# A change to a kernel

A Trainium2 kernel in raw Bass. Each change is traced through the code before it is run; then its result is given, and at the end why.

## The inputs

The reference program's inputs, by name, type and shape:

~~~text
x: float32 [8, 512, 256]
ctx_512: float32 [8, 1601, 128]
g_xattn: float32 [1]
g_ffn: float32 [1]
L0_xattn_Wk: float32 [256, 256]
L0_xattn_bk: float32 [256]
L0_xattn_Wq: float32 [256, 256]
L0_xattn_bq: float32 [256]
L0_xattn_Wv: float32 [256, 256]
L0_xattn_bv: float32 [256]
L0_xattn_Wck: float32 [128, 256]
L0_xattn_bck: float32 [256]
L0_xattn_Wcq: float32 [256, 256]
L0_xattn_bcq: float32 [256]
L0_xattn_Wcv: float32 [128, 256]
L0_xattn_bcv: float32 [256]
L0_xattn_Wp: float32 [256, 256]
L0_xattn_bp: float32 [256]
L0_ffn_router_W: float32 [2, 256, 6]
L0_ffn_router_b: float32 [2, 6]
L0_ffn_gate_bias: float32 [2, 6]
L0_ffn_exp_Wup: float32 [6, 256, 256]
L0_ffn_exp_bup: float32 [6, 256]
L0_ffn_exp_Wg: float32 [6, 256, 256]
L0_ffn_exp_bg: float32 [6, 256]
L0_ffn_exp_Wdown: float32 [6, 256, 256]
L0_ffn_exp_bdown: float32 [6, 256]
L0_ffn_share_Wup: float32 [256, 512]
L0_ffn_share_bup: float32 [512]
L0_ffn_share_Wg: float32 [256, 256]
L0_ffn_share_bg: float32 [256]
L0_ffn_share_Wdown: float32 [256, 256]
L0_ffn_share_bdown: float32 [256]
L0_ffn_norm_w: float32 [2, 256]
~~~

## The kernel

This version passes the check below. Parts that the changes do not touch are left out, as marked.

~~~python
from contextlib import ExitStack
import numpy as np
import concourse.bass as bass
import concourse.mybir as mybir
from concourse.alu_op_type import AluOpType as ALU
ACT = mybir.ActivationFunctionType
AX = mybir.AxisListType
F32, F32R, BF16 = mybir.dt.float32, mybir.dt.float32r, mybir.dt.bfloat16
P = 128
B, T, C = 8, 512, 256
H, D = 16, 16
TC, CC = 1601, 128
KC = C // P
QT = T // P
G = 4
NG = H // G
NI = B * NG
GC = G * D
NK = T + TC
CTXT = -(-TC // P)
NKT = QT + CTXT
LASTK = TC - (CTXT - 1) * P
TCE = TC + TC % 2
SCALE = 1.0 / float(np.sqrt(D))
# ... lines 25 to 30 left out
KROWS = D * len(QPART)
NKE = NK + NK % 2
# ... lines 33 to 36 left out
class Res:
# ... lines 38 to 43 left out
    def sem(self, name):
        s = self.ctx.enter_context(self.nc.semaphore(self.prefix + name))
        self.sems.append(s)
        return s
# ... lines 48 to 57 left out
    def carrier(self, eng):
        if id(eng) not in self.spare:
            self.spare[id(eng)] = self.sem(f"spare{len(self.spare)}")
# ... lines 61 to 65 left out
def stage_project(nc, a, QS, KS, VS, idf):
    with ExitStack() as ctx:
        r_ = Res(nc, ctx, "pj_")
# ... lines 69 to 86 left out
        s_w, s_wH, s_wL = r_.sem("w"), r_.sem("wH"), r_.sem("wL")
        s_x, s_c = r_.sem("x"), r_.sem("c")
        s_cst, s_ln, s_var, s_rstd, s_xn = (r_.sem(n) for n in ("cst", "ln", "var", "rstd", "xn"))
        s_T, s_xH, s_xL = r_.sem("T"), r_.sem("xH"), r_.sem("xL")
        s_ctxH, s_ctxL = r_.sem("ctxH"), r_.sem("ctxL")
        s_out, s_h, s_fin = (r_.sem(n) for n in ("out", "h", "fin"))
        s_wr = {n: r_.sem("wr_" + n) for n in ("q0", "q1", "k0", "k1", "c0", "c1", "v")}
# ... lines 94 to 117 left out
        with nc.Block() as block:
# ... lines 119 to 162 left out
            def _(pool):
                pool.memset(expo[:, :], -0.5).then_inc(s_cst, 1)
                pool.memset(ctxr[:, TC:TCE], 0.0).then_inc(s_cst, 1)
                pool.memset(vbuf[:, :, NKT - 1, :], 0.0).then_inc(s_cst, 1)
                def power(n):
                    pool.wait_ge(s_cst, 4)
# ... lines 169 to 173 left out
            def _(dve):
                dve.wait_ge(s_cst, 4)
# ... lines 176 to 244 left out
            def _(act):
# ... lines 246 to 255 left out
                def ctx_high(n):
                    act.wait_ge(s_c, 16 * (n + 1) + 1)
                    act.wait_ge(s_cst, 4)
# ... lines 259 to 274 left out
                    if more:
                        ctx_high(b + 1)
                x_high(0)
                ctx_high(0)
                with act.Fori(0, B - 1) as b:
                    body(b, True)
                body(B - 1, False)
            @block.tensor
            def _(pe):
                def transpose_x(n):
                    pe.wait_ge(s_xn, QT * (n + 1) + 1)
                    pe.wait_ge(s_xL, KC * n + 1)
                    for c in range(KC):
                        for t in range(QT):
                            ins = pe.transpose(tps[c][:, t * P:(t + 1) * P], xn[:, t, c * P:(c + 1) * P], idf[:, :])
                        ins.then_inc(s_T, 1)
                def body(b, more):
                    for k, o in enumerate(outs):
                        if k == NSELF and more:
                            transpose_x(b + 1)
                        bank = acc[k % NBANK]
                        if k == 0:
                            pe.wait_ge(s_xL, KC * (b + 1) + 1)
                        if k == NSELF:
                            pe.wait_ge(s_ctxL, b + 2)
                        prev = k - NBANK if k >= NBANK else max(i for i in range(NO) if i % NBANK == k) - NO
                        pe.wait_ge(s_fin, NO * (b + 1) + prev + 2)
                        if o[0] in "qk":
                            w, cg = o[1], o[2]
                            for c in range(KC):
                                cols = slice(cg * P, (cg + 1) * P)
                                ins = mm3(pe, bank[:, :], wH[:, w, c, cols], wL[:, w, c, cols], xH[:, c, :], xL[:, c, :],
                                          c == 0, c == KC - 1)
                        elif o[0] == "vs":
                            for i in range(2):
                                tok = slice((o[1] + i) * P, (o[1] + i + 1) * P)
                                for c in range(KC):
                                    ins = mm3(pe, bank[:, i * C:(i + 1) * C], xH[:, c, tok], xL[:, c, tok],
                                              wH[:, 3, c, :], wL[:, 3, c, :], c == 0, c == KC - 1)
                        elif o[0] == "c":
                            cols = slice(o[2] * P, (o[2] + 1) * P)
                            at, n = o[1], o[4]
                            ins = mm3(pe, bank[:, 0:n], cH[:, 0, cols], cL[:, 0, cols], ctxH[:, at:at + n],
                                      ctxL[:, at:at + n], True, True)
                        else:
                            for i in range(2):
                                tt = o[1] + i
                                if tt >= CTXT:
                                    continue
                                rows = LASTK if tt == CTXT - 1 else P
                                tok = slice(tt * P, tt * P + rows)
                                ins = mm3(pe, bank[0:rows, i * C:(i + 1) * C], ctxH[:, tok], ctxL[:, tok],
                                          cH[:, 1, :], cL[:, 1, :], True, True)
                        ins.then_inc(s_out, 1)
                pe.wait_ge(s_wL, 7)
                transpose_x(0)
                with pe.Fori(0, B - 1) as b:
                    body(b, True)
                body(B - 1, False)
def stage_attend(nc, QS, KS, VS, YS, XS, idf, idm, mqm):
    with ExitStack() as ctx:
        r_ = Res(nc, ctx, "at_")
        NU, NP, NB = 3, 3, 3
        K = [r_.sb(f"K{u}", [P, 2, NKE], F32R) for u in range(NU)]
        Q = [r_.sb(f"Q{u}", [P, 2, 2, T], F32R) for u in range(NU)]
        vraw = [r_.sb(f"vraw{u}", [P, NKT, GC]) for u in range(2)]
        V = [r_.sb(f"V{u}", [P, NKT, G, 2 * D]) for u in range(2)]
        Pt = [r_.sb(f"P{u}", [P, G, T]) for u in range(NP)]
        zero = r_.sb("zero", [64 - KROWS, 2, 2, T])
        part = r_.sb("part", [P, 2, 2, QT, 4])
        mx = r_.sb("mx", [P, 2, 2, 2, QT])
        sh = [r_.sb(f"sh{k}", [G * QT, 2, P], F32R) for k in range(2)]
        O = [r_.sb(f"O{k}", [P, T]) for k in range(2)]
        den = r_.sb("den", [P, 2, QT, G])
        yk = [r_.sb(f"y{k}", [P, QT, G, D]) for k in range(2)]
        ysum = [r_.sb(f"ysum{u}", [P, QT, GC]) for u in range(2)]
        ST = [r_.ps(f"ST{i}", [P, T]) for i in range(NB)]
        R = [r_.ps(f"R{i}", [P, 2, T]) for i in range(2)]
        OP = r_.ps("OP", [P, T])
        s_ld = [r_.sem(f"ld{u}") for u in range(NU)]
# ... lines 355 to 361 stand in the diff
        LAST = NKT - 1
        NST = NKT * G
        LOADS = 20
        XC = 402
        XOFF = [0, 400, 800, TC - XC]
        mtiles = [("x", p, q, c) for p in range(2) for q in range(QT) for c in range(4)]
        NMX = len(mtiles)
        mtiles += [("s", p, q) for p in range(2) for q in range(QT)]
        NM = len(mtiles)
        def key_tile(s):
            return QT + s if s < CTXT else s - CTXT
        def kind_of(s):
            return CROSS if s < CTXT else SELF
        def st_cols(s):
            return 0 if s < CTXT else key_tile(s) * P
        def st_rows(s):
            return LASTK if s == CTXT - 1 else P
        def halves(s):
            c0, mid = st_cols(s), T // 2
            if s < CTXT:
                return [(0, mid), (mid, T)]
            return [(mid, T), (c0, mid)] if c0 < mid else [(c0, T)]
        def item_events(n):
            nxt = n + 1 < NI
            ev, done = [], 0
            for s in range(NKT):
                for half in range(2):
                    if s < CTXT - 1:
                        upto = (2 * s + half + 1) * NMX // (2 * (CTXT - 1))
                    else:
                        upto = min(NM, NMX + 2 * (s - CTXT + 1) + half + 1)
                    ms = [("MAX", n + 1, m) for m in range(done, upto)] if nxt else []
                    done = upto
                    if s < LAST or nxt:
                        ev += [("ST", *((n, s + 1) if s < LAST else (n + 1, 0)), 2 * half + h) for h in range(2)]
                    if (s, half) == (CTXT - 1, 1) and nxt:
                        ev.append(("SHIFT", n + 1, CROSS))
                    ev += ms[:1]
                    if half == 0:
                        b = (n, s - 1) if s else (n - 1, LAST)
                        if b[0] >= 0:
                            ev.append(("AV", *b, halves(b[1])[-1]))
                    elif len(halves(s)) > 1:
                        ev.append(("AV", n, s, halves(s)[0]))
                    ev += ms[1:]
                    if (s, half) == (1, 0) and n:
                        ev.append(("OUT", n - 1, SELF))
                    if (s, half) == (2, 1):
                        ev.append(("SHIFT", n, SELF))
                    if (s, half) == (CTXT + 1, 0):
                        ev.append(("OUT", n, CROSS))
            return ev
        events = [("MAX", 0, m) for m in range(NMX)] + [("SHIFT", 0, CROSS)]
        events += [("MAX", 0, m) for m in range(NMX, NM)] + [("ST", 0, 0, h) for h in range(G)]
        for n in range(NI):
            events += item_events(n)
        events += [("AV", NI - 1, LAST, halves(LAST)[-1]), ("OUT", NI - 1, SELF)]
        av_done = {}
        for e in events:
            if e[0] == "AV":
                av_done["all"] = av_done[e[1:3]] = av_done.get("all", 0) + 1
        slot = {e: k for k, e in enumerate(x for x in events if x[0] in ("MAX", "SHIFT", "OUT"))}
        with nc.Block() as block:
            @block.sync
            def _(sp):
                def load(n):
                    u = n % NU
# ... lines 429 to 436 stand in the diff
                                         KS[KPART[r]].rearrange("(i p h d) c -> i h d p c", i=NI, p=2, h=2)[n, h]
                                         ).then_inc(s_ld[u], 16)
                            for kind in range(2):
                                q = QS[QPART[r]].rearrange("(i p h d) (k c) -> i h k d p c", i=NI, p=2, h=2, k=2)
                                sp.dma_start(Q[u][rows, kind].bitcast(F32), q[n, h, kind]).then_inc(s_ld[u], 16)
                    for h in range(2):
                        sp.dma_start(Q[u][64 * h + KROWS:64 * h + 64, :, :, :].bitcast(F32), zero[:, :, :, :]).then_inc(s_ld[u], 16)
                def load_values(n):
                    if n >= 2:
                        sp.wait_ge(s_v, n - 1)
                    sp.dma_start(vraw[n % 2][:, :, :], VS[n]).then_inc(s_vld[n % 2], 16)
                def shift_rows(n, kind):
                    sp.wait_ge(s_drain, slot["SHIFT", n, kind] + 1)
                    for h in range(2):
                        for r in range(2):
                            row = 64 * h + KROWS + r
                            sp.dma_start(Q[n % NU][row:row + 1, kind].bitcast(F32),
                                         sh[kind][2 * QT * h:2 * QT * (h + 1), r].bitcast(F32)).then_inc(s_shd[kind], 16)
# ... lines 455 to 463 stand in the diff
                        blocks = dst.shape[0] // P
                        for b in range(n, blocks, NI):
                            sp.dma_start(dst[b * P:(b + 1) * P, :].rearrange("(q r) c -> q (r c)", q=64 - KROWS),
                                         zero[:, :, :, :].rearrange("r k p c -> r (k p c)")).then_inc(s_xs, 16)
                for n in range(NI):
                    if n + 2 < NI:
                        load(n + 2)
                        load_values(n + 2)
                    clear(n)
                    shift_rows(n, SELF)
                    if n >= 1:
                        store(n - 1)
                    if n + 1 < NI:
                        shift_rows(n + 1, CROSS)
                store(NI - 1)
                for u in range(2):
                    sp.wait_ge(s_yst[u], 16 * (NI // 2))
                sp.wait_ge(s_xs, sum(16 * (dst.shape[0] // P) for dst in XS))
# ... lines 482 to 495 stand in the diff
                    for s in range(CTXT, NKT):
                        c0 = st_cols(s)
                        pool.wait_ge(s_ex, NST * n + G * (s + 1))
                        diag = Pt[(NKT * n + s) % NP][:, :, c0:c0 + P]
                        pool.affine_select(out=diag, in_=diag, compare_op=ALU.is_ge, fill=0.0, base=0,
                                           pattern=[[0, G], [1, P]], channel_multiplier=-1).then_inc(s_msk, 1)
                    pool.wait_ge(s_drain, slot["OUT", n, SELF] + 1)
                    if n >= 2:
                        pool.wait_ge(s_yst[n % 2], 16 * (n // 2))
                    pool.tensor_tensor(ysum[n % 2][:, :, :].rearrange("p t c -> p (t c)"),
                                       yk[0][:, :, :, :].rearrange("p t h d -> p (t h d)"),
                                       yk[1][:, :, :, :].rearrange("p t h d -> p (t h d)"), ALU.add).then_inc(s_ya, 1)
# ... lines 508 to 516 stand in the diff
                        dve.tensor_reduce(mx[:, SELF, :, p, q], buf[:, :, 0:(q + 1) * P], AX.X, ALU.max).then_inc(s_drain, 1)
                        return
                    _, p, q, c = mtiles[m]
                    dve.tensor_reduce(part[:, :, p, q, c], buf[:, :, 0:XC], AX.X, ALU.max).then_inc(s_drain, 1)
                    if m == NMX - 1:
                        dve.wait_ge(s_drain, k + 1)
                        dve.tensor_reduce(mx[:, CROSS].rearrange("p h r q -> p (h r q)"),
                                          part[:, :, :, :, :].rearrange("p h r q c -> p (h r q) c"), AX.X, ALU.max
                                          ).then_inc(s_pm, 1)
                def shift_parts(n, kind, k, buf):
                    t, out = buf[0:G * QT, 0, 0:P], sh[kind]
                    if n >= 1:
                        dve.wait_ge(s_shd[kind], 64 * n)
                    dve.tensor_scalar(out[:, 0], t, -1.0, None, ALU.mult).then_inc(s_sr, 1)
                    dve.wait_ge(s_sr, 2 * n + (2 if kind == SELF else 1))
                    dve.scalar_tensor_tensor(out[:, 1], t, -1.0, out[:, 0].bitcast(F32), ALU.mult, ALU.subtract
                                             ).then_inc(s_drain, 1)
                def output(n, kind, buf):
                    t = buf[:, 0, :].rearrange("p (q h e) -> p q h e", q=QT, h=G)
                    dve.reciprocal(den[:, kind], t[:, :, :, D]).then_inc(s_rc, 1)
                    dve.wait_ge(s_rc, 2 * n + (2 if kind == SELF else 1))
                    if n >= 1:
                        dve.wait_ge(s_ya, n)
                    dk = bcast(den[:, kind].rearrange("p q (h o) -> p (q h) o", o=1), D, 2)
                    dve.tensor_tensor(yk[kind][:, :, :, :].rearrange("p q h d -> p (q h) d"),
                                      t[:, :, :, 0:D].rearrange("p q h d -> p (q h) d"), dk, ALU.mult
                                      ).then_inc(s_drain, 1)
                for e in events:
                    if e not in slot:
                        continue
                    k, n = slot[e], e[1]
                    dve.wait_ge(s_fill, k + 1)
                    if e[0] == "MAX":
                        reduce_tile(n, e[2], k, R[k % 2])
                    elif e[0] == "SHIFT":
                        shift_parts(n, e[2], k, R[k % 2])
                    else:
                        output(n, e[2], R[k % 2])
            @block.scalar
            def _(act):
                def exp(n, s, h):
                    rows, c0 = st_rows(s), st_cols(s)
                    act.wait_ge(s_st, NST * n + s * G + h + 1)
                    if h == 0 and NKT * n + s >= NP:
                        act.wait_ge(s_av, av_done[divmod(NKT * n + s - NP, NKT)])
                    act.activation(Pt[(NKT * n + s) % NP][0:rows, h, c0:T], ST[(NST * n + s * G + h) % NB][0:rows, c0:T],
                                   ACT.Exp, scale=SCALE).then_inc(s_ex, 1)
                for e in events:
                    if e[0] == "ST":
                        exp(e[1], e[2], e[3])
                    elif e[0] == "AV" and e[2] in (CTXT - 1, LAST) and e[3] == halves(e[2])[-1]:
                        act.wait_ge(s_av, av_done[e[1:3]])
                        act.activation(O[kind_of(e[2])][:, :], OP[:, :], ACT.Copy).then_inc(s_oe, 1)
            @block.tensor
            def _(pe):
                def max_tile(n, m, buf):
                    u = n % NU
                    if mtiles[m][0] == "s":
                        _, p, q = mtiles[m]
                        w = (q + 1) * P
                        for h in range(2):
                            r0 = 64 * h
                            pe.matmul(buf[:, h, 0:w], Q[u][r0:r0 + 64, SELF, p, q * P:w], K[u][r0:r0 + 64, p, 0:w],
                                      start=True, stop=True)
                        for j in range(2):
                            for h in range(2):
                                r0 = 64 * h
                                ins = pe.matmul(buf[:, h, w - P:w], idm[r0:r0 + 64, j, :], mqm[r0:r0 + 64, j, :], start=False,
                                                stop=True, skip_group_check=True)
                        return ins
                    _, p, q, c = mtiles[m]
                    at = T + XOFF[c]
                    for h in range(2):
                        r0 = 64 * h
                        ins = pe.matmul(buf[:, h, 0:XC], Q[u][r0:r0 + 64, CROSS, p, q * P:(q + 1) * P],
                                        K[u][r0:r0 + 64, p, at:at + XC], start=True, stop=True)
                    return ins
                def scores(n, s, h):
                    kind, rows, c0 = kind_of(s), st_rows(s), st_cols(s)
                    if h == 0 and s in (0, CTXT):
# ... lines 597 to 601 left out
                    pe.matmul(ST[t % NB][0:rows, c0:T], K[n % NU][half, p, keys], Q[n % NU][half, kind, p, c0:T],
                              start=True, stop=True).then_inc(s_st, 1)
                def values(n, s, cols):
                    rows, at, masked = st_rows(s), slice(*cols), cols == halves(s)[-1]
                    pe.wait_ge(s_ex, NST * n + (s + 1) * G)
                    if s == 0:
                        pe.wait_ge(s_v, n + 1)
# ... lines 609 to 614 left out
                    for h in range(G):
                        ins = pe.matmul(OP[32 * h:32 * h + 2 * D, at], V[n % 2][0:rows, key_tile(s), h, :],
# ... lines 617 to 620 left out
                for e in events:
# ... lines 622 to 632 left out
                    if e[0] == "MAX":
                        if e[2] == 0:
                            pe.wait_ge(s_ld[n % NU], 16 * LOADS * (n // NU + 1))
# ... lines 636 to 647 left out
def fold_programs(r_, a, w, comb, bias):
    NU = 2
    upT, up, wg, wd = ([r_.sb(f"{n}{u}", [P, KC, IW]) for u in range(NU)] for n in ("upT", "up", "wg", "wd"))
    bg = r_.sb("bg", [P, NX, KC])
    s_b, s_H, s_L, s_c, s_cH, s_cL, s_bi, s_bo = (r_.sem("f" + n) for n in ("b", "H", "L", "c", "cH", "cL", "bi", "bo"))
    s_ld = [r_.sem(f"fld{u}") for u in range(NU)]
    NIT = NX // NU
    def sync(sp):
# ... lines 656 to 658 left out
        with sp.Fori(0, NIT) as it:
            for u in range(NU):
                e = NU * it + u
# ... lines 662 to 665 left out
                for dst, src in ((upT, "WupT"), (up, "Wup"), (wg, "Wg"), (wd, "Wd")):
                    sp.dma_start(dst[u][:, :, :], a[src][bass.ds(e, 1)].rearrange("o (k p) n -> p (o k) n", p=P)
                                 ).then_inc(s_ld[u], 16)
    def at(t, e):
        return t[:, bass.ds(e, 1)].rearrange("p o k n -> p (o k) n")
    def scalar(act):
        def body(it, last):
            for u in range(NU):
                e = NU * it + u
                act.wait_ge(s_ld[u], 64 * (it + 1) + 1)
                end = last and u == NU - 1
# ... lines 677 to 684 left out
    def vector(dve):
        def low(dst, src, high, e):
            return dve.tensor_tensor(at(dst, e), src, at(high, e).bitcast(F32), ALU.subtract)
        def body(it, last):
            for u in range(NU):
                e = NU * it + u
                dve.wait_ge(s_H, 2 * e + 2 + 1)
                end = last and u == NU - 1
# ... lines 693 to 704 left out
    def tensor(pe):
        pe.wait_ge(s_b, 33)
        with pe.Fori(0, NIT) as it:
            for u in range(NU):
                e = NU * it + u
                pe.wait_ge(s_ld[u], 64 * (it + 1) + 1)
# ... lines 711 to 724 left out
def stage_mix(nc, a, YS, X1S, FS, w, tg, idf):
    with ExitStack() as ctx:
        r_ = Res(nc, ctx, "mx_")
        wraw, wH, wL = r_.sb("wraw", [P, KC, C]), r_.sb("wH", [P, KC, C], F32R), r_.sb("wL", [P, KC, C], F32R)
        bp = r_.sb("bp", [P, QT, C])
        NU = 2
        y, x1, xf = ([r_.sb(f"{n}{u}", [P, QT, C]) for u in range(NU)] for n in ("y", "x1", "xf"))
        x = r_.sb("x", [P, B, QT * C])
        yH, yL = ([r_.sb(f"{n}{u}", [P, KC, T], F32R) for u in range(NU)] for n in ("yH", "yL"))
        st6, st2 = ([r_.sb(f"{n}{u}", [P, QT, m]) for u in range(NU)] for n, m in (("st6", 6), ("st2", 2)))
        var, rstd = ([r_.sb(f"{n}{u}", [P, QT]) for u in range(NU)] for n in ("var", "rstd"))
        expo = r_.sb("expo", [P, QT])
        tp = [r_.ps(f"tp{c}", [P, T]) for c in range(KC)]
        op = [[r_.ps(f"op{u}{i}", [P, 2, C]) for i in range(2)] for u in range(NU)]
        s_w, s_wH, s_wL, s_bp, s_xb, s_T, s_yH, s_yL, s_op, s_x1, s_st, s_ln, s_rs, s_xf, s_e = (
            r_.sem(n) for n in ("w", "wH", "wL", "bp", "xb", "T", "yH", "yL", "op", "x1", "st", "ln", "rs", "xf", "e"))
        s_ly, s_lx, s_so = ([r_.sem(f"{n}{u}") for u in range(NU)] for n in ("ly", "lx", "so"))
# ... lines 742 to 756 left out
        fold, credit = fold_programs(r_, a, w, [t[:, :].rearrange("p (k n) -> p k n", k=KC) for t in tp],
                                     [op[u][0][:, 0, :] for u in range(NU)])
        r_.prime(credit)
        with nc.Block() as block:
            @block.sync
            def _(sp):
# ... lines 763 to 765 left out
                def load(b, u, h):
                    sp.wait_ge(s_T, KC * before(b, 2) + 1)
                    for g in range(NG):
                        sp.dma_start(y[u][:, :, g * GC:(g + 1) * GC],
                                     YS[bass.ds(NG * b + g, 1)].rearrange("o p t c -> (o p) t c")).then_inc(s_ly[u], 16)
                    sp.wait_ge(s_lx[u], 16 * h + 1)
                    sp.dma_start(x[:, bass.ds(b, 1)].rearrange("p o (t c) -> p (o t) c", t=QT),
                                 a["x"][bass.ds(b, 1)].rearrange("o (t p) c -> p (o t) c", p=P)).then_inc(s_lx[u], 16)
                for b in range(NU):
                    load(b, b, 0)
                with sp.Fori(1, B // 2) as h:
                    for u in range(NU):
                        load(2 * h + u, u, h)
# ... lines 779 to 794 left out
            def _(act):
# ... lines 796 to 812 left out
                for u in range(NU):
# ... lines 814 to 876 left out
def stage_experts(nc, a, FS, X1S, XS, RS, ZS, w, tg, out, idf):
    with ExitStack() as ctx:
        r_ = Res(nc, ctx, "ex_")
# ... lines 880 to 914 left out
        tri, ones = r_.sb("tri", [P, P], BF16), r_.sb("ones", [P, P], BF16)
# ... lines 916 to 1068 left out
        s_c, s_pool, s_raw, s_bc, s_bcT, s_br, s_rw = (r_.sem(n) for n in ("c", "pool", "raw", "bc", "bcT", "br", "rw"))
        s_nw = r_.sem("nw")
        s_ld = [r_.sem(f"ld{b}") for b in range(B)]
        s_T, s_xH, s_xL, s_G, s_gate, s_d, s_th, s_M, s_rk, s_y, s_idx = (
            r_.sem(n) for n in ("T", "xH", "xL", "G", "gate", "d", "th", "M", "rk", "y", "idx"))
        s_up, s_sg, s_a, s_sum, s_aH, s_aL, s_dn, s_z = (r_.sem(n) for n in ("up", "sg", "a", "sum", "aH", "aL", "dn", "z"))
        s_xt, s_bxH, s_bxL, s_at, s_abH, s_abL, s_rb = (r_.sem(n) for n in ("xt", "bxH", "bxL", "at", "abH", "abL", "rb"))
        s_xb, s_rs = ([r_.sem(f"{n}{u}") for u in range(NX3)] for n in ("xb", "rs"))
        s_sc = [r_.sem(f"sc{h}") for h in range(NHF)]
        s_zs, s_zl, s_ga, s_x1 = ([r_.sem(f"{n}{u}") for u in range(2)] for n in ("zs", "zl", "ga", "x1"))
        s_e1, s_e2, s_ss, s_ms, s_rr, s_en, s_eo, s_out = (r_.sem(n) for n in ("e1", "e2", "ss", "ms", "rr", "en", "eo", "out"))
        def half_and_tile(e):
            return e[1] % NHF, (e[1] % NHF) * HT + e[2]
        with nc.Block() as block:
            @block.sync
            def _(sp):
                sp.dma_start(rraw[:, :, :, :], a["router_W"]).then_inc(s_c, 16)
                sp.dma_start(XR[:, 0:QT, :], FS[0]).then_inc(s_ld[0], 16)
# ... lines 1087 to 1093 left out
                for b in range(1, B):
                    sp.dma_start(XR[:, b * QT:(b + 1) * QT, :], FS[b]).then_inc(s_ld[b], 16)
# ... lines 1096 to 1140 left out
            def _(pool):
# ... lines 1142 to 1145 left out
                pool.memset(ones[:, :], 1.0).then_inc(s_pool, 1)
# ... lines 1147 to 1191 left out
            def _(dve):
# ... lines 1193 to 1264 left out
                for e in events:
# ... lines 1266 to 1291 left out
                    elif e[0] == "S":
# ... lines 1293 to 1297 left out
                        if passes[pid][0] < NHF:
                            dve.wait_ge(s_ld[tile // QT], 16)
# ... lines 1300 to 1429 left out
            def _(pe):
# ... lines 1431 to 1453 left out
                for e in events:
                    if e[0] == "T":
                        _, pid, c = e
                        tile = tiles_of(pid)
                        if passes[pid][0] < NHF:
                            pe.wait_ge(s_ld[tile // QT], 16)
# ... lines 1460 to 1479 left out
                    elif e[0] == "RT":
# ... lines 1481 to 1485 left out
                        for j in range(HT):
                            ins = pe.matmul(RK[:, j + 1:HT + 1, :], ones[:, :], bcast(Mb[:, j:j + 1, :], HT - j, 1),
# ... lines 1488 to 1552 left out
def stage_constants(nc, a, idf, idm, mqm, tg, graw):
    with ExitStack() as ctx:
        r_ = Res(nc, ctx, "co_")
        s_g, s_m = r_.sem("g"), r_.sem("m")
# ... lines 1557 to 1593 left out
        r_ = Res(nc, ctx, "c_")
# ... lines 1595 to 1602 left out
        w.update(bu=r_.sb("bu", [P, NX, KC]), bc=r_.sb("bc", [P, NX, KC]))
# ... lines 1604 to 1614 left out
    d.update(x=f("x"), ctxT=f("ctx_512").transpose(0, 2, 1), g_xattn=f("g_xattn"), g_ffn=f("g_ffn"),
             Wup=up, WupT=up.transpose(0, 2, 1), Wg=shared("exp_Wg", "share_Wg"), Wd=shared("exp_Wdown", "share_Wdown"),
             bup=cols(bup).transpose(2, 0, 1), bg=cols(shared("exp_bg", "share_bg")).transpose(2, 0, 1),
             bur=ffn("exp_bup"), bd=np.concatenate([ffn("exp_bdown"), ffn("share_bdown")[None]]),
             router_W=ffn("router_W").reshape(NL, KC, P, NE).transpose(2, 0, 1, 3), router_b=ffn("router_b"), gate_bias=ffn("gate_bias"), norm_w=ffn("norm_w"))
# ... lines 1620 to 1631 left out
~~~

## The check

Each version is built for the chip and then run in the instruction-level simulator with its race detector on. The run must end, and the outputs must be finite and agree with the reference within bounds. A version can fail by a data race, a semaphore race, a deadlock, NaN or inf, wrong values, a read of memory that it has not written, or a refusal by the build. The simulator fills memory that was never written with NaN and refuses most reads of bytes that still belong to an earlier tile.

## Change 1, to the kernel above

~~~diff
--- before.py
+++ after.py
@@ -355,7 +355,7 @@
         s_vld = [r_.sem(f"vld{u}") for u in range(2)]
         s_yst = [r_.sem(f"yst{u}") for u in range(2)]
         s_shd = [r_.sem(f"shd{k}") for k in range(2)]
-        s_xs = r_.sem("xs")
+        s_xs, s_one = r_.sem("xs"), r_.sem("one")
         (s_cst, s_v, s_st, s_ex, s_msk, s_av, s_fill, s_drain, s_oe, s_ya, s_pm, s_sr, s_rc) = (
             r_.sem(n) for n in ("cst", "v", "st", "ex", "msk", "av", "fill", "drain", "oe", "ya", "pm", "sr", "rc"))
         SELF, CROSS = 0, 1
@@ -429,8 +429,10 @@
                     if n >= NU:
                         sp.wait_ge(s_st, NST * (n - NU + 1))
                     for r in range(3):
-                        if r == 2 and n < NU:
-                            sp.wait_ge(s_cst, 2 * (n + 1) + 1)
+                        if r == 2 and n == 0:
+                            sp.wait_ge(s_cst, 3)
+                        elif r == 2 and n < NU:
+                            sp.wait_ge(s_one, 2 * n + 2)
                         for h in range(2):
                             rows = slice(64 * h + r * D, 64 * h + (r + 1) * D)
                             sp.dma_start(K[u][rows, :, 0:NK].bitcast(F32),
@@ -455,9 +457,11 @@
                 def store(n):
                     sp.wait_ge(s_ya, n + 1)
                     sp.dma_start(YS[n], ysum[n % 2][:, :, :]).then_inc(s_yst[n % 2], 16)
-                for n in range(2):
-                    load(n)
-                    load_values(n)
+                load(0)
+                load_values(0)
+                sp.wait_ge(s_ld[0], 16 * LOADS)
+                load(1)
+                load_values(1)
                 shift_rows(0, CROSS)
                 def clear(n):
                     for dst in XS:
@@ -482,14 +486,22 @@
             @block.gpsimd
             def _(pool):
                 for u in range(2):
-                    pool.memset(V[u][:, :, :, D:2 * D], 1.0)
+                    pool.memset(V[u][:, :, :, D:2 * D], 1.0).then_inc(s_one, 1)
+                def ones(n):
+                    for h in range(2):
+                        pool.wait_ge(s_one, 2 * n + h)
+                        pool.memset(K[n][64 * h + 32:64 * h + 64, :, :].bitcast(F32), 1.0).then_inc(s_one, 1)
+                    pool.wait_ge(s_one, 2 * n + 2)
                 def values(n):
                     pool.wait_ge(s_vld[n % 2], 16 * (n // 2 + 1))
                     if n >= 2:
                         pool.wait_ge(s_av, av_done[n - 2, LAST])
                     pool.tensor_copy(V[n % 2][:, :, :, 0:D],
                                      vraw[n % 2][:, :, :].rearrange("p t (h d) -> p t h d", h=G)).then_inc(s_v, 1)
+                ones(1)
                 values(0)
+                pool.wait_ge(s_v, 1)
+                ones(2)
                 for n in range(NI):
                     if n + 1 < NI:
                         values(n + 1)
@@ -508,9 +520,8 @@
             @block.vector
             def _(dve):
                 dve.memset(zero[:, :, :, :], 0.0).then_inc(s_cst, 1)
-                for u in range(NU):
-                    for h in range(2):
-                        dve.memset(K[u][64 * h + 32:64 * h + 64, :, :].bitcast(F32), 1.0).then_inc(s_cst, 1)
+                for h in range(2):
+                    dve.memset(K[0][64 * h + 32:64 * h + 64, :, :].bitcast(F32), 1.0).then_inc(s_cst, 1)
                 def reduce_tile(n, m, k, buf):
                     if mtiles[m][0] == "s":
                         _, p, q = mtiles[m]
~~~

### Trace

1. The hunks in order.
 - Hunk 1 adds a semaphore `s_one` beside `s_xs` in `stage_attend`.
 - Hunk 2 changes the wait before the `r == 2` loads of `load(n)`: item 0 waits on `s_cst`, items 1 and 2 on `s_one`. It touches rows 32 to 47 and 96 to 111 of `K[0..2]`, and the later `Q` zero rows.
 - Hunk 3 unrolls the first two loads and puts `sp.wait_ge(s_ld[0], 16 * LOADS)` between them.
 - Hunk 4 adds `.then_inc(s_one, 1)` to the `V` memsets, defines `ones(n)` on gpsimd for `K[1]` and `K[2]`, and calls it around `values(0)`, with a wait on `s_v`.
 - Hunk 5 reduces the vector engine's memsets to `K[0]` only.

2. Values of `s_cst`. The vector engine increments once for `zero` and once for each of the two `K[0]` halves, so the total is 3 instead of 1 + 6 = 7. The old waits were 3, 5 and 7. The remaining printed wait is `sp.wait_ge(s_cst, 3)`, and all three increments are needed to meet it. No other increment can stand in for one of them: the old wait of 7 matched the seven printed increments exactly.

3. Could another engine still wait for 5 or 7 on `s_cst`? In `stage_attend` every printed wait on it is in `load`. Lines 597-601, 622-632 and 636-647 of the tensor queue are left out, so they cannot be read. The printed tensor code takes K readiness from `pe.wait_ge(s_ld[n % NU], 16 * LOADS * (n // NU + 1))`, and the loads come behind the memsets, so a second wait on `s_cst` has no printed purpose. Nothing printed waits above 3.

4. Values of `s_one`. Two `V` memsets bring it to 2. `ones(1)` with h=0 waits for 2*1+0 = 2, then its memset makes 3. With h=1 it waits for 3 and makes 4, and the closing wait is 4. `ones(2)` waits for 4, makes 5, waits for 5, makes 6, and waits for 6. Every new increment from 3 on is issued only after all earlier ones have been seen, so each value names a fixed set of memsets. The first two are issued back to back on one queue, but the first wait needs both. The sync queue waits for 2*1+2 = 4 in `load(1)` and 2*2+2 = 6 in `load(2)`. Both match the completed pairs.

5. Does a load overwrite a K row before its memset? The memset covers rows 32 to 63 of each half. `r = 0` and `r = 1` write rows 0 to 31 of each half, which are disjoint from it. `r = 2` writes rows 32 to 47 and stands behind the wait. For `K[1]` that wait is `s_one` 4, for `K[2]` 6, for `K[0]` `s_cst` 3. From item 3 on, neither branch waits, and no memset is repeated; the ones in rows 48 to 63 persist because `KROWS` is 48 with three parts of 16. The write-after-write order closes on these waits.

6. Are the ones in rows 48 to 63 visible to the tensor engine? Its matmuls read 64 rows from `r0`, including those. It waits for the full 320 of `s_ld[u]`. Of the 20 DMAs, those with `r = 2` and the two zero-row DMAs are issued after the memset wait, so the full count implies the memset is done. This holds for `u` = 1 and 2 through the sync queue's `s_one` waits.

7. `LOADS`: 3 values of r, times 2 halves, times 1 K DMA plus 2 Q DMAs, is 18, plus 2 zero-row DMAs is 20. `16 * 20 = 320` is therefore exactly what `load(0)` adds to `s_ld[0]`. The new wait is not short or over. The Trainium skill's DMA page says only the full count means all data landed; 320 is the full count. The next adder to `s_ld[0]` is `load(3)`, issued much later on the same queue behind `s_st`, so no other increments can meet it.

8. Does `zero` keep its ordering? The old `load(1)` and `load(2)` waited on `s_cst` 5 and 7. Now they wait only on `s_one`, which the vector engine never touches. The zero-row DMAs of `load(1)` read `zero`. The sync queue has already passed `s_cst >= 3` in `load(0)`, and `zero` is written once, before that. The same earlier wait covers `clear`, which reads `zero` too.

9. Is there a cycle at start-up? Sync: `load(0)` needs only vector memsets, `load_values(0)` is issued before the new wait, then 320 arrives from DMAs already issued. `load(1)` needs `s_one` 4, and gpsimd reaches that without waiting on anything but its own memsets. Then `shift_rows(0, CROSS)` waits on `s_drain`, which needs item 0's MAX tiles and thus `K[0]` and `Q[0]` alone. Gpsimd: `values(0)` needs `s_vld[0]` 16, already issued. `pool.wait_ge(s_v, 1)` is met by that copy, and `ones(2)` follows. Sync's `load(2)`, in the first loop trip, needs 6, which depends on nothing downstream. No cycle appears.

10. Does the delay of `values(1)` behind `ones(2)` block anything? `values(1)` is called in the first loop trip as before, and waits for `s_vld[1]` 16 from `load_values(1)`. On the sync queue that DMA stands behind `load(1)`, which needs only `s_one` 4. It lies before `shift_rows(0, CROSS)`, so it does not wait on the tensor engine. For n >= 2, `values(n)` is unchanged.

11. `V` ones columns. Columns D to 2D are written by memset, columns 0 to D by `tensor_copy`. The tensor engine waits `s_v >= n + 1`. Now `ones(1)` holds the gpsimd queue until both `V` memsets have completed, before `values(0)` is issued, so `s_v` implies the ones explicitly. The skill warns that consecutive gpsimd instructions are no barrier between cores; here the semaphore wait gives the order.

12. Is the gpsimd memset legal? The operand is SBUF, fp32 through `bitcast(F32)`, 32 partitions starting at 32 or 96, 2 x 2114 elements contiguous in each partition. The skill's GPSIMD page lists `memset` among its operations, and PSUM is not involved. The value 1.0 is exact in any rounding of the float32r view. `K[n]` with n = 1, 2 lies within the three buffers. No SBUF is added, and the printed semaphores of the stage sum to 3+2+2+2+2+13 = 24.

13. Could gpsimd's memset of `K[2]`, now later, meet a reader? The first reader of `K[2]` is item 2's MAX, after `s_ld[2]` is full, which is behind `s_one` 6. The memset of `K[1]` is likewise ahead of item 1's MAX. The DVE writes to `K[0]` and the gpsimd writes to the others touch different tensors.

14. Weighing. The riskiest new access is gpsimd's memset of `K[2]`, issued after `values(0)`, while the sync queue loads the same rows. `sp.wait_ge(s_one, 2 * n + 2)`, which is 6, closes it, and the tensor reads follow through the full `s_ld[2]`. The values written are the same. The residual doubt is an unseen wait on `s_cst` above 3, for which nothing printed gives a reason. The forecast is a pass.

Verdict before the run: it passes the check (chance of passing: 94 in 100).

### Result

The version passed the check. It also gave the right result on a Trainium2 chip.

## Why change 1 passed

A near version failed with a data race:

~~~text
RaceCondition: Serialization hazard (Pool instruction with Q7 core 2 writing SBUF partitions 32-47 then Pool instruction with Q7 core 0 writing SBUF partitions 32-47): the earlier instruction is Pool instruction #31 and engine Pool is only synchronized with Pool instructions through #29 when the current instruction issues; two Q7 cores both reading, or both writing, the same 16 SBUF partitions at the same time can corrupt data and hang the Pool engine (seen on trn2 hardware). Make the Pool engine wait for the earlier instruction's completion before it issues the current one.
Earlier instruction:
[cut]
~~~

From that version to this one:

~~~diff
--- before.py
+++ after.py
@@ -433,5 +433,5 @@
                             sp.wait_ge(s_cst, 3)
                         elif r == 2 and n < NU:
-                            sp.wait_ge(s_one, 2 * n)
+                            sp.wait_ge(s_one, 2 * n + 2)
                         for h in range(2):
                             rows = slice(64 * h + r * D, 64 * h + (r + 1) * D)
@@ -487,8 +487,10 @@
             def _(pool):
                 for u in range(2):
-                    pool.memset(V[u][:, :, :, D:2 * D], 1.0)
+                    pool.memset(V[u][:, :, :, D:2 * D], 1.0).then_inc(s_one, 1)
                 def ones(n):
                     for h in range(2):
+                        pool.wait_ge(s_one, 2 * n + h)
                         pool.memset(K[n][64 * h + 32:64 * h + 64, :, :].bitcast(F32), 1.0).then_inc(s_one, 1)
+                    pool.wait_ge(s_one, 2 * n + 2)
                 def values(n):
                     pool.wait_ge(s_vld[n % 2], 16 * (n // 2 + 1))
@@ -499,4 +501,5 @@
                 ones(1)
                 values(0)
+                pool.wait_ge(s_v, 1)
                 ones(2)
                 for n in range(NI):
~~~

The weak place is the Pool queue where full-height and 32-partition operands follow each other. `V[u][:, :, :, D:2 * D]` and the copy in `values(0)` start at partition 0, so Q7 core 2 writes partitions 32-47. `K[n][64 * h + 32:64 * h + 64, :, :]` with h = 0 starts at 32, so core 0 writes those same partitions. The tensors differ, but the message forbids two cores both reading, or both writing, one 16-partition group at the same time.

The near version issued `V` memsets, `ones(1)`, `values(0)` and `ones(2)` with no wait for the preceding Pool writer. Its message reports core 2, then core 0, on 32-47. Instruction #31 is likely the second `V` memset; the message as shown names no tensor.

Here both `V` memsets increment `s_one`, and `pool.wait_ge(s_one, 2 * n + h)` is 2 before the first `K[1]` memset. The wait for 4 ends `ones(1)` before the copy. `pool.wait_ge(s_v, 1)` ends the copy before `ones(2)`, and the wait for 6 ends that before `values(1)`. The two extra increments turn the sync queue's waits from 2 and 4 into 4 and 6.

The rule comes from the message. The GPSIMD page supports its half about completion: consecutive Pool instructions are no barrier between cores. The original kernel had the `K` memsets on the vector engine, so this pair did not arise. The chip run passed too.

The trace in hindsight. The forecast was right, but the main risk was only partly closed. Step 4 decided it: its waits 2, 3, 4, 4, 5, 6 recount correctly. Step 11 cites the missing barrier between cores, but only for the ones in `V`. Step 9 treats `pool.wait_ge(s_v, 1)` as a deadlock question, never as protection of the copy against `ones(2)`. Step 14 ranks the sync loads of `K[2]` highest, whereas the near version shows the Pool pair was the danger.

Recounted: `NKE` is 2114, the loads are 18 + 2 = 20, and the semaphores sum to 24.

Step 5's `KROWS` of 48 rests on the left-out `QPART`. Step 3's doubt about an unseen `s_cst` wait above 3 is settled by the run ending.

To carry over. When memsets move to the Pool engine, count Q7 cores from each operand's start partition. Where neighbouring Pool instructions start at different partitions, check for a completion wait between them even if they touch different tensors.
